# A change to a kernel

A Trainium2 kernel in raw Bass for eight cores. Each change is traced through the code before it is run; then its result is given, and at the end why.

## The inputs

From the reference program:

~~~python
kernel_name = 'mk_conv_seq_d4_conv_nchw512_r4_8c0bff'
~~~

The reference program's inputs, by name, type and shape, before any split over the cores:

~~~text
x: float32 [16, 128, 16, 16]
L0_conv_lpu_w: float32 [128, 1, 3, 3]
L0_conv_qkv_w: float32 [384, 128]
L0_conv_out_w: float32 [128, 128]
L0_conv_cpb_w1: float32 [128, 2]
L0_conv_cpb_w2: float32 [16, 128]
L0_conv_logits_scale: float32 [16, 1, 1]
L0_conv_gamma1: float32 [128]
L0_conv_beta1: float32 [128]
L0_conv_gamma2: float32 [128]
L0_conv_beta2: float32 [128]
L0_conv_pw1_w: float32 [512, 128]
L0_conv_dw_w: float32 [512, 1, 3, 3]
L0_conv_pw2_w: float32 [128, 512]
L0_conv_sr_scale: float32 []
L0_conv_sr_bias: float32 []
L0_conv_rs1: float32 [128]
L0_conv_rs2: float32 [128]
L1_conv_w1s: float32 [32, 128, 1, 1]
L1_conv_w1a: float32 [32, 32, 1, 1]
L1_conv_w2s: float32 [32, 32, 3, 3]
L1_conv_w2a: float32 [32, 32, 3, 3]
L1_conv_w3s: float32 [128, 32, 1, 1]
L1_conv_w3a: float32 [128, 128, 1, 1]
L1_conv_g1: float32 [32]
L1_conv_b1: float32 [32]
L1_conv_m1: float32 [32]
L1_conv_v1: float32 [32]
L1_conv_g2: float32 [32]
L1_conv_b2: float32 [32]
L1_conv_m2: float32 [32]
L1_conv_v2: float32 [32]
L1_conv_g3: float32 [128]
L1_conv_b3: float32 [128]
L1_conv_m3: float32 [128]
L1_conv_v3: float32 [128]
L2_conv_q1_w: float32 [64, 128]
L2_conv_q1_b: float32 [64]
L2_conv_bn1_g: float32 [64]
L2_conv_bn1_b: float32 [64]
L2_conv_bn1_m: float32 [64]
L2_conv_bn1_v: float32 [64]
L2_conv_q2_w: float32 [32, 64]
L2_conv_q2_b: float32 [32]
L2_conv_bn2_g: float32 [32]
L2_conv_bn2_b: float32 [32]
L2_conv_bn2_m: float32 [32]
L2_conv_bn2_v: float32 [32]
L2_conv_p1_w: float32 [64, 64]
L2_conv_p1_b: float32 [64]
L2_conv_fus_w: float32 [128, 128, 3, 3]
L2_conv_fus_b: float32 [128]
L2_conv_bn3_g: float32 [128]
L2_conv_bn3_b: float32 [128]
L2_conv_bn3_m: float32 [128]
L2_conv_bn3_v: float32 [128]
L2_conv_gamma: float32 [1]
L3_conv_Wq: float32 [128, 128]
L3_conv_bq: float32 [128]
L3_conv_Wk: float32 [128, 128]
L3_conv_bk: float32 [128]
L3_conv_Wv: float32 [128, 128]
L3_conv_bv: float32 [128]
L3_conv_Wo: float32 [128, 128]
L3_conv_bo: float32 [128]
~~~

## The kernel

This version passes the check below. Parts that the changes do not touch are left out, as marked.

~~~python
import math
from contextlib import ExitStack
import numpy as np
import concourse.bass as bass
from concourse import mybir
F32 = mybir.dt.float32
BF16 = mybir.dt.bfloat16
I32 = mybir.dt.int32
ALU = mybir.AluOpType
ACT = mybir.ActivationFunctionType
AX = mybir.AxisListType
CORES = 8
IMAGES, C, H, W = 16, 128, 16, 16
B = IMAGES // CORES
PX = H * W
NPX = B * PX
PH, PW = H + 2, W + 2
TAPS, CENTRE = 9, 4
NH, HD = 16, 8
WS, SHIFT = 8, 4
WT = WS * WS
HG = 4
RG = NH // HG
PAIR = 2 * WT
HID = 4 * C
HC = HID // C
DENSE, DEPTH = ((0, 1), (0, 1)), ((2, 3), (2, 3))
SPARSE = [0]
for depth in DEPTH:
# ... lines 30 to 35 stand in the diff
CPB = SIDE ** 2
P1 = 32
GR = 4
OS = P1 // GR
C2, C4 = C // 2, C // 4
TXW = C2 + C + C4
EW = C + C4
KX = 3
LN_EPS, BN_EPS, NORM_MIN = 8e-8, 1e-5, 1e-12
ROOT2 = float(np.float32(math.sqrt(2.0)))
PAR = ["lpu"] * TAPS + ["g1", "b1", "g2", "b2", "rs1", "rs2", "srs", "srb", "ls"] \
    + ["v"] * 6 + ["g"] * 6 + ["m"] * 6 + ["b"] * 6 + ["cb"] * 6 + ["p1b", "gamma", "bq", "bk", "bo", "bv"]
COL = {name: PAR.index(name) for name in PAR}
BNS = 6
RAWW = P1 + KX * P1 + C
ACT_OS = (1, 4, 6)
ACT_OUT = {o for i, o in enumerate(P1 * j + k for k in range(P1) for j in range(GR)) if i * 13 % 32 < 13}
PACKS = {
    "early": [("par", len(PAR)), ("ident", C), ("cw2", NH)],
    "attn": [("wqkv", 3 * C), ("same_head", C), ("headmask", HG), ("raw", RAWW)],
    "ffn": [("wo", C), ("pw1", HID), ("dwc", HC * TAPS), ("pw2", HC * C)],
    "adder": [("w1a", OS), ("w2a", TAPS * OS), ("w3a", C), ("sel8", OS * P1), ("sel32", 2 * P1 - 1), ("half8", P1), ("half32", C), ("fold", C)],
    "late": [("q1", C2), ("fus", TAPS * C), ("l3", 4 * C)],
}
WIDTH = {pack: sum(n for _, n in parts) for pack, parts in PACKS.items()}
INPUTS = {"x": (B, C, PX), "cpb": (2, C + CPB), "mask": (C - WT, 2 * PAIR + NH * WT), "dw": (len(DENSE[0]) * TAPS * C,), "narrow": (C2, KX * C4 + C2), **{p: (C, n) for p, n in WIDTH.items()}}
class Chain:
    def __init__(self, eng, sem):
        self.eng, self.sem, self.n = eng, sem, 0
    def mark(self, ins):
        self.n += 1
        ins.then_inc(self.sem, 1)
        return self.n
    def wait(self, n=None):
        self.eng.wait_ge(self.sem, self.n if n is None else n)
# ... lines 71 to 73 left out
def build(nc, dram, out):
    ctx = ExitStack()
    with ctx:
        def sb(name, shape, dt=F32):
            return ctx.enter_context(nc.sbuf_tensor(name, shape, dt))
        def sem(name):
            return ctx.enter_context(nc.semaphore(name))
        tiles = {p: sb(f"{p}_pack", [C, n]) for p, n in WIDTH.items()}
        part = {}
        for p, parts in PACKS.items():
            at = 0
            for name, n in parts:
# ... lines 86 to 93 left out
        sel8 = part["sel8"].rearrange("p (s o) -> p s o", s=OS)
        q1, l3 = part["q1"], part["l3"]
        fus = part["fus"].rearrange("p (t o) -> p t o", t=TAPS)
# ... lines 97 to 99 left out
        ffw = sb("ffw", [C, len(DENSE[0]), TAPS, C])
        narrow = sb("narrow", [C2, KX * C4 + C2])
        q2, p1 = narrow[:, 0:KX * C4], narrow[:, KX * C4:KX * C4 + C2]
        diag = sb("diag", [C, TAPS, C])
# ... lines 104 to 112 left out
        n1a, n2a, n3a = sb("n1a", [C, OS]), sb("n2a", [C, TAPS * OS]), sb("n3a", [C, C])
        w2_sum, half_w1, half_w2, half_w3 = sb("w2_sum", [C, OS]), sb("half_w1", [C, P1]), sb("half_w2", [C, P1]), sb("half_w3", [C, C])
# ... lines 115 to 137 left out
        products = sb("products", [C, B, TAPS, H, W])
# ... lines 139 to 142 left out
        parts = sb("parts", [C, B, PX])
# ... lines 144 to 151 left out
        py1 = sb("py1", [C2 + 1, B, PX])
        mix = sb("mix", [C2 + 1, C2 + C4])
# ... lines 154 to 156 left out
        e_out = sb("e_out", [C2, B, EW])
# ... lines 158 to 160 left out
        x5 = sb("x5", [C, B, PX])
        q_s, k_s, vw = qn, kn, xw
        low3, sum4, rec4 = sb("low3", [C, B, 2]), sb("sum4", [C, B, 2]), sb("rec4", [C, B, 2])
        pix, pix_t = (t[:].rearrange("p b (h n) -> p b h n", h=2) for t in (qk_sq, qk_raw))
        result = sb("result", [C, B, PX])
        PB = ctx.enter_context(nc.psum_tensor("PB", [C, 8, NPX], F32))
        early_in, cpb_in, attn_in, ffn_in, adder_in, late_in, narrow_in, tab_out, pos_in, mask_in, stored = (
            sem(n) for n in ("early_in", "cpb_in", "attn_in", "ffn_in", "adder_in", "late_in", "narrow_in", "tab_out", "pos_in", "mask_in", "stored"))
        dw_in = [sem(f"dw_in{m}") for m in DENSE[0]]
        x_in = [sem(f"x_in{b}") for b in range(B)]
        dve_own, act_own, pool_own = sem("dve_own"), sem("act_own"), sem("pool_own")
        zeroed, ls_dve, diag_dve, diag_act, gate_pe, gate_dve, tab_pe, tab_act, ident_pool, sd_act, halves_dve, pw2_act, pw2m_act, ffw_pool, b2_pe, b2_act, \
            wvo_pe, wvo_act, maskl_pool, zeros_pool = (sem(n) for n in (
                "zeroed", "ls_dve", "diag_dve", "diag_act", "gate_pe", "gate_dve", "tab_pe", "tab_act", "ident_pool", "sd_act", "halves_dve", "pw2_act", "pw2m_act",
                "ffw_pool", "b2_pe", "b2_act", "wvo_pe", "wvo_act", "maskl_pool", "zeros_pool"))
        ls_act, t3_act, xw_pool, raw2_dve, wide_pool, x4p_pool, py2_pool = (sem(n) for n in ("ls_act", "t3_act", "xw_pool", "raw2_dve", "wide_pool", "x4p_pool", "py2_pool"))
        pad_act, lpu_pe, x1_act, x1_dve, selt_pe, qk_pe, qk_dve, v_pe, sq_act, nrm_pe, nrm_act, rnorm_dve, rnorm_pe, kn_dve, qbd_dve, qn_dve, qbd_act, vbd_act, score_pe, top_dve, sub_pe, exp_act, \
            prob_dve, pv_pe, ot_act, ot_dve, mean_dve, proj_pe = (sem(n) for n in (
                "pad_act", "lpu_pe", "x1_act", "x1_dve", "selt_pe", "qk_pe", "qk_dve", "v_pe", "sq_act", "nrm_pe", "nrm_act", "rnorm_dve", "rnorm_pe", "kn_dve", "qbd_dve", "qn_dve", "qbd_act", "vbd_act", "score_pe",
                "top_dve", "sub_pe", "exp_act", "prob_dve", "pv_pe", "ot_act", "ot_dve", "mean_dve", "proj_pe"))
        lsq_act, var_pe, sd1_act, res_act, x2_dve, hid_pe, hid_act, dense_pe, sums_dve, h2_act, h2_dve, y_pe = (sem(n) for n in (
# ... lines 182 to 189 stand in the diff
            attn_dve, gw_pe, gw_act, fus_pe, x5_act = (sem(n) for n in (
                "q1_pe", "py1_act", "fold_pe", "mix_dve", "q2_pe", "py2_act", "turn_pe", "tx_dve", "mixed_pe", "mixed_dve", "mixed_act", "energy_pe", "eout_dve",
                "eout_act", "fine_pe", "low_dve", "exp2_act", "attn_dve", "gw_pe", "gw_act", "fus_pe", "x5_act"))
        qk3_pe, vw_pe, q3_act, k3_dve, vw_dve, score3_pe, low3_dve, exp3_act, pix_dve, turn3_pe, pt_act, pt_dve, out3_pe, res_dve = (sem(n) for n in (
            "qk3_pe", "vw_pe", "q3_act", "k3_dve", "vw_dve", "score3_pe", "low3_dve", "exp3_act", "pix_dve", "turn3_pe", "pt_act", "pt_dve", "out3_pe", "res_dve"))
        def col(name, k=0, n=C):
            return par[0:n, COL[name] + k:COL[name] + k + 1]
        def bn(ap, k, lo=0, hi=C):
            return ap[lo:hi, k:k + 1]
        def inside(t, b):
            return t[:, b, 1:1 + H, 1:1 + W]
        def shifted(t, b, tap):
            return t[:, b, tap // KX:tap // KX + H, tap % KX:tap % KX + W]
        def rows(ap):
            return ap.rearrange("p (y x) -> p y x", y=H)
        def window_pair(b, p):
            base = x1[:, b, :]
            return bass.AP(base.tensor, base.offset + p * WS * W + SHIFT, [list(base.ap[0]), [WS, 2], [W, WS], [1, WS]])
        def bank(b, k):
            return PB[:, 4 * b + k]
        def by_head(b, p):
            return PB[:, 4 * b:4 * b + 4, 256 * p:256 * p + 256]
        def mixed(b):
            return PB[:, 4 * b + 3, 0:2 * (C2 + C4)].rearrange("p (h n) -> p h n", h=2)
        def energy(b):
            return PB[0:C2, 4 * b + 3, PX:PX + EW]
        def fine(b):
            return PB[:, 4 * b + 3, NPX - C4:NPX]
        taps = [CENTRE] + [t for t in range(TAPS) if t != CENTRE]
        DIAG_ACT = (1, 3, 5, 7)
        units = [(1, b, os) for b in range(B) for os in range(OS)] + [(2, t, os) for t in range(TAPS) for os in range(OS)] \
            + [(3, 0, P1 * j + k) for k in range(P1) for j in range(GR)]
        VECTOR, SCALAR = range(2)
        def engine(layer, u):
            return SCALAR if (u in ACT_OUT if layer == 3 else u in ACT_OS) else VECTOR
        count = [0, 0]
        numbered = []
        for unit in units:
            e = engine(unit[0], unit[2])
            numbered.append((*unit, e, count[e]))
            count[e] += 1
        def layer_units(layer, e, b=None):
            return [(tap, u, i) for l, tap, u, on, i in numbered if l == layer and on == e and (b is None or tap == b)]
        def spread_table(eng, y):
            return eng.dma_start(posraw[y * WS:y * WS + WS, :].rearrange("p (h n) -> p h n", h=NH), postab[:, :, (WS - 1 - y) * WS:(WS - 1 - y) * WS + WT])
        def summed(eng, layer, b=B - 1):
            for e, used in ((VECTOR, used_dve), (SCALAR, used_act)):
                eng.wait_ge(used, 1 + max(i for l, tap, _, on, i in numbered if on == e and l == layer and (l > 1 or tap == b)))
# ... lines 238 to 261 left out
        def _(pool):
            own = Chain(pool, pool_own)
            pool.memset(zeros[:, :], 0.0).then_inc(zeros_pool, 1)
            pool.memset(xp[:], 0.0).then_inc(zeroed, 1)
            for cell, value in ((eps_bn, BN_EPS), (eps_ln, LN_EPS), (one, 1.0), (junk, 1.0)):
                pool.memset(cell, value).then_inc(zeroed, 1)
            pool.memset(mean_w, 1.0 / C).then_inc(zeroed, 1)
            pool.wait_ge(early_in, 16)
            pool.tensor_copy(ident_b[:, :], ident).then_inc(ident_pool, 1)
            pool.tensor_scalar(bias_keys[0:WT].rearrange("k p (w i) -> k (p w) i", w=2), ident[0:WT, 0:WT].unsqueeze(1).to_broadcast([WT, 4, WT]), 16.0, None, ALU.mult).then_inc(ident_pool, 1)
            pool.wait_ge(gate_dve, 1)
            pool.memset(vbd[:], 0.0).then_inc(zeroed, 1)
            for b in range(B):
                if b == 0:
                    pool.wait_ge(x1_act, 2)
                else:
                    pool.wait_ge(x1_dve, 1)
                for p in range(2):
                    pool.tensor_copy(xw[:, b, p].rearrange("p (w y x) -> p w y x", w=2, y=WS), window_pair(b, p)).then_inc(xw_pool, 1)
            pool.wait_ge(attn_in, 16)
            pool.wait_ge(ls_act, 1)
# ... lines 283 to 288 stand in the diff
            def fuse(m):
                pool.tensor_tensor(ffw[:, m], ffw[:, m], pw1[:, C * m:C * m + C].unsqueeze(1).to_broadcast([C, TAPS, C]), ALU.mult).then_inc(ffw_pool, 1)
            centre(0)
            pool.wait_ge(ffn_in, 16)
            pool.wait_ge(score_pe, 1)
            fuse(0)
            centre(1)
            pool.wait_ge(sums_dve, 1)
            fuse(1)
            pool.wait_ge(raw2_dve, 1)
            pool.tensor_copy(shift1[:, :].rearrange("p (g o) -> p g o", g=GR), raw2[:, 0:P1].unsqueeze(1).to_broadcast([C, GR, P1])).then_inc(wide_pool, 1)
            for g in range(GR):
                pool.tensor_copy(shift2[:, :, P1 * g:P1 * g + P1], raw2[0:KX * P1, P1:P1 + KX * P1].rearrange("p (t o) -> p t o", t=KX)).then_inc(wide_pool, 1)
            pool.tensor_scalar(q_bias, col("bq"), float(C) ** -0.5, None, ALU.mult).then_inc(ffw_pool, 1)
            for b in range(B):
                pool.wait_ge(x4_act, b + 1)
                pool.tensor_copy(inside(x4p, b), rows(x4[:, b])).then_inc(x4p_pool, 1)
            pool.wait_ge(x4p_pool, B)
            for b in range(B):
                pool.wait_ge(py2_act, b + 1)
                for k in range(KX):
                    if b + k:
                        pool.wait_ge(py2_pool, KX * b + k)
                    lo, at = C4 * k, 2 + PW + 1 - k
                    dst = py2[lo:lo + C4, b, at:at + H * PW].rearrange("p (y x) -> p y x", x=PW)[:, :, 0:W]
                    pool.tensor_copy(dst, rows(py2_row[lo:lo + C4, b])).then_inc(py2_pool, 1)
        @block.scalar
        def _(act):
# ... lines 317 to 325 left out
            act.wait_ge(zeroed, 1)
            act.copy(inside(xp, 0), rows(x_raw[:, 0])).then_inc(pad_act, 1)
            act.wait_ge(tab_pe, 1)
            got = PB[0:NH, 3, 0:CPB]
            shifts = bass.AP(got.tensor, got.offset, [list(got.ap[0]), [1, WS], [SIDE, SIDE], [1, WS]])
            act.activation(tabs[:, :].rearrange("h (k r x) -> h k r x", k=WS, x=WS)[:, ::-1], shifts, ACT.Sigmoid).then_inc(tab_act, 1)
            act.wait_ge(zeroed, 6)
            act.activation(bn_sd, par[:, COL["v"]:COL["v"] + BNS], ACT.Sqrt, bias=eps_bn).then_inc(sd_act, 1)
            act.wait_ge(lpu_pe, 1)
            act.copy(x1[:, 0, 0:PX], PB[:, 0, 0:PX]).then_inc(x1_act, 1)
            act.copy(x1[:, 0, PX:PX + SHIFT], PB[:, 0, 0:SHIFT]).then_inc(x1_act, 1)
# ... lines 337 to 348 left out
            def values(b):
                for p in range(2):
                    base = vbd[:, 2 * b + p]
                    dst = bass.AP(base.tensor, base.offset, [list(base.ap[0]), [HG * P1, RG], [P1 + HD, HG], [1, HD]])
                    act.copy(dst, PB[:, 6, PX * b + C * p:PX * b + C * p + C].rearrange("k (r h d) -> k r h d", r=RG, h=HG)).then_inc(vbd_act, 1)
            def exps(b):
                for r in range(RG):
                    act.wait_ge(sub_pe, RG * b + r + 1)
                    act.activation(prob[:, b, r].rearrange("k p h i -> k (p h i)"), bank(b, r), ACT.Exp).then_inc(exp_act, 1)
            def residual(b):
                act.activation(res[:, b], x1[:, b, 0:PX], ACT.Identity, bias=col("b1"), scale=col("rs1")).then_inc(res_act, 1)
            def reorder(eng, b, half):
                dst = ot[:, b, (1 - half) * C:(1 - half) * C + C].rearrange("c (i p t) -> c p i t", i=4, p=2)
                return eng(dst, bank(b, 1 + half)[:, 0:C].rearrange("c (p i t) -> c p i t", p=2, i=4))
            act.wait_ge(zeroed, 7)
# ... lines 364 to 385 left out
            act.copy(y_bias, bank(0, 0)[:, NPX - 1:NPX]).then_inc(b2_act, 1)
            act.wait_ge(pv_pe, 2)
            reorder(act.copy, 0, 0).then_inc(ot_act, 1)
            act.activation(junk, junk, ACT.Sqrt)
            def norm1(b):
                act.wait_ge(proj_pe, b + 1)
                act.activation(ln_sq[:, b], bank(b, 3)[:, 0:PX], ACT.Square).then_inc(lsq_act, 1)
                act.wait_ge(var_pe, b + 1)
                act.activation(ln_r[:, b], bank(b, 0)[:, 0:2], ACT.Sqrt, bias=eps_ln).then_inc(sd1_act, 1)
                act.activation(normed[:, b], bank(b, 3)[:, 0:PX], ACT.Copy, scale=col("g1")).then_inc(lnt1_act, 1)
            def hidden(b):
                act.wait_ge(zeroed, 9)
                for i, m in enumerate(DEPTH[b]):
                    act.wait_ge(hid_pe, SPARSE[b] + i + 1)
                    act.copy(inside(hid, SPARSE[b] + i), rows(bank(b, m)[:, 0:PX])).then_inc(hid_act, 1)
# ... lines 401 to 403 left out
            def squared_relu(b, m):
                act.wait_ge(dense_pe, sum(len(d) for d in DENSE[0:b]) + m + 1)
                own.link(act.activation(h2[:, m, b], bank(b, m)[:, 0:PX], ACT.Relu))
                act.activation(h2[:, m, b], h2[:, m, b], ACT.Square).then_inc(h2_act, 1)
            def norm2(b):
                act.wait_ge(y_pe, b + 1)
                act.activation(ln_sq[:, b], bank(b, 2)[:, 0:PX], ACT.Square, bias=y_bias).then_inc(ysq_act, 1)
                act.wait_ge(yvar_pe, b + 1)
                act.activation(ln_r[:, b], bank(b, 1)[:, 0:2], ACT.Sqrt, bias=eps_ln).then_inc(ysd_act, 1)
                act.activation(normed[:, b], bank(b, 2)[:, 0:PX], ACT.Identity, bias=y_bias).then_inc(lnt2_act, 1)
            norm1(0)
            act.wait_ge(pv_pe, 4)
            reorder(act.copy, 1, 0).then_inc(ot_act, 1)
# ... lines 417 to 425 left out
            squared_relu(1, 0)
            def distance(src, bias, i):
                if i >= ACT_SLOTS:
                    act.wait_ge(used_act, i - ACT_SLOTS + 1)
                slot = act_slot[:, i % ACT_SLOTS]
                slot = slot.rearrange("p (b y x) -> p b y x", b=B, y=H) if len(src.shape) == 4 else slot
                slot = slot.rearrange("p (b n) -> p b n", b=B) if len(src.shape) == 3 else slot
                act.activation(slot[:, 0:PX] if len(src.shape) == 2 else slot, src, ACT.Abs, bias=bias, scale=0.5).then_inc(unit_act, 1)
            def first_units(b):
                for _, os, i in layer_units(1, SCALAR, b):
                    distance(t1[:, PX * b:PX * b + PX], n1a[:, os:os + 1], i)
            def first_relu(b):
                act.wait_ge(fold1_pe, b + 1)
                act.activation(a1x[:, b, 1:1 + H], rows(PB[0:KX * P1, 4 * b + 1, 0:PX]), ACT.Relu, bias=bn(bn_bias, 0, 0, KX * P1),
                               scale=bn(bn_nscale, 0, 0, KX * P1)).then_inc(a1_act, 1)
            act.wait_ge(zeroed, 11)
            act.wait_ge(c1_pe, 1)
            act.copy(t1[:, 0:PX], bank(0, 0)[:, 0:PX]).then_inc(t1_act, 1)
            act.wait_ge(halves_dve, 1)
            act.wait_ge(t1_act, 1)
# ... lines 446 to 451 stand in the diff
            act.wait_ge(c2_pe, 1)
            act.copy(inside(t2p, 0), rows(bank(0, 2)[:, 0:PX])).then_inc(t2_act, 1)
            first_relu(1)
            act.wait_ge(wvo_pe, 1)
            act.copy(wvo[:, :], PB[:, 7, 0:C]).then_inc(wvo_act, 1)
            act.activation(o_bias, PB[:, 7, C:C + 1], ACT.Identity, bias=col("bo")).then_inc(wvo_act, 1)
            act.wait_ge(t2_act, 1)
            act.wait_ge(t2_dve, 1)
# ... lines 460 to 471 stand in the diff
                act.wait_ge(sum3_dve, b + 1)
                act.activation(x4[:, b], sum3[:, b], ACT.Relu, bias=bn(bn_bias, 2)).then_inc(x4_act, 1)
            for b in range(B):
                act.wait_ge(q1_pe, b + 1)
                act.activation(py1[0:C2, b], PB[0:C2, 4 * b, 0:PX], ACT.Relu, bias=bn(bn_bias, 3, 0, C2), scale=bn(bn_scale, 3, 0, C2)).then_inc(py1_act, 1)
            act.wait_ge(mixed_pe, 2)
            act.copy(tx[:, 1, :, 0:C2], mixed(1)[:, :, 0:C2]).then_inc(mixed_act, 1)
            act.activation(tx[:, 1, :, C2 + C:TXW], mixed(1)[:, :, C2:C2 + C4], ACT.Relu).then_inc(mixed_act, 1)
            for b in range(B):
                act.wait_ge(q2_pe, b + 1)
                act.activation(py2_row[:, b], PB[0:KX * C4, 4 * b, PX:2 * PX], ACT.Relu, bias=bn(bn_bias, 4, 0, KX * C4), scale=bn(bn_scale, 4, 0, KX * C4)).then_inc(py2_act, 1)
            act.wait_ge(energy_pe, 2)
            act.activation(e_out[:, 1], energy(1), ACT.Identity, bias=col("p1b", 0, C2)).then_inc(eout_act, 1)
            for b in range(B):
                act.wait_ge(low_dve, b + 1)
                act.activation(attn[:, b], fine(b), ACT.Exp, bias=low[:, b:b + 1], scale=-1.0, accum_out=esum[:, b:b + 1]).then_inc(exp2_act, 1)
            for b in range(B):
                act.wait_ge(gw_pe, b + 1)
                act.copy(gw[:, b], PB[0:KX * C4, 4 * b + 1, 0:KX * C]).then_inc(gw_act, 1)
            for b in range(B):
# ... lines 492 to 500 left out
            for b in range(B):
                act.wait_ge(turn3_pe, b + 1)
                act.copy(pix_t[:, b, 0], PB[:, 4 * b + 3, 0:PX]).then_inc(pt_act, 1)
        @block.vector
        def _(dve):
# ... lines 506 to 509 left out
            for t in range(TAPS):
# ... lines 511 to 515 left out
            dve.wait_ge(zeroed, 1)
# ... lines 517 to 520 left out
            for k, t in enumerate(taps):
                tap = shifted(xp, 1, t)
                own.link(dve.scalar_tensor_tensor(acc, tap, col("lpu", t), acc if k else tap, ALU.mult, ALU.add))
# ... lines 524 to 534 left out
            def normalise(b):
                dve.wait_ge(rnorm_pe, 1)
                dve.wait_ge(qk_dve, b + 1)
                for k, (to, done) in enumerate(((qn, qn_dve), (kn, kn_dve))):
# ... lines 539 to 563 left out
            def halves():
                dve.wait_ge(adder_in, 16)
                own.mark(dve.tensor_scalar(n1a[:, :], w1a, -0.5, None, ALU.mult))
                own.link(dve.tensor_tensor(half_w1[:, :].rearrange("p (g s) -> p g s", g=GR), half8.rearrange("p (g s) -> p g s", g=GR),
                                           w1a.unsqueeze(1).to_broadcast([C, GR, OS]), ALU.mult))
                dve.sem_inc(halves_dve, 1)
            def halves_second():
                own.mark(dve.tensor_scalar(n2a[:, :], w2a, -0.5, None, ALU.mult))
                own.link(dve.tensor_reduce(w2_sum[:, :], w2a.rearrange("p (t s) -> p s t", t=TAPS), AX.X, ALU.add))
                dve.tensor_tensor(half_w2[:, :].rearrange("p (g s) -> p g s", g=GR), half8.rearrange("p (g s) -> p g s", g=GR),
                                  w2_sum[:, :].unsqueeze(1).to_broadcast([C, GR, OS]), ALU.mult).then_inc(halves_dve, 1)
# ... lines 575 to 602 left out
            def reorder(b):
                dve.wait_ge(pv_pe, 2 * b + 2)
                dst = ot[:, b, 0:C].rearrange("c (i p t) -> c p i t", i=4, p=2)
                dve.tensor_copy(dst, bank(b, 2)[:, 0:C].rearrange("c (p i t) -> c p i t", p=2, i=4)).then_inc(ot_dve, 1)
# ... lines 607 to 612 left out
            def norm1_end(b):
                dve.wait_ge(rep1_pe, b + 1)
                dve.wait_ge(lnt1_act, b + 1)
                own.link(dve.tensor_tensor(normed[:, b], normed[:, b], bank(b, 0)[:, 0:PX], ALU.mult))
                dve.wait_ge(res_act, b + 1)
                dve.wait_ge(zeroed, 8)
                dve.tensor_tensor(inside(x2p, b), rows(normed[:, b]), rows(res[:, b]), ALU.add).then_inc(x2_dve, 1)
            def depthwise(b, some):
                dve.wait_ge(hid_act, SPARSE[b] + len(DEPTH[b]))
                for k in some:
                    for i, m in enumerate(DEPTH[b]):
                        tap, acc = shifted(hid, SPARSE[b] + i, taps[k]), conv[:, SPARSE[b] + i]
                        if k:
                            own.wait(own.n - len(DEPTH[b]) + 1)
                        own.mark(dve.scalar_tensor_tensor(acc, tap, dwc[:, m, taps[k]:taps[k] + 1], acc if k else tap, ALU.mult, ALU.add))
                if TAPS - 1 in some:
                    own.wait()
                    for i, m in enumerate(DEPTH[b]):
                        acc = conv[:, SPARSE[b] + i]
                        dve.scalar_tensor_tensor(rows(h2[:, m, b]), acc, 0.0, acc, ALU.max, ALU.mult).then_inc(h2_dve, 1)
            def norm2(b):
                dve.wait_ge(ysd_act, b + 1)
                dve.reciprocal(ln_r[:, b], ln_r[:, b]).then_inc(rec2_dve, 1)
            def norm2_end(b):
                dve.wait_ge(rep2_pe, b + 1)
                dve.wait_ge(lnt2_act, b + 1)
                own.link(dve.tensor_tensor(normed[:, b], normed[:, b], bank(b, 1)[:, 0:PX], ALU.mult))
# ... lines 640 to 649 left out
            probabilities(0, range(2))
            row_sums(1)
            reorder(0)
            head_total(1)
            head_reciprocal(1)
            norm1(0)
            probabilities(1, range(0, 1))
            norm1_end(0)
            probabilities(1, range(1, 2))
            reorder(1)
            depthwise(0, range(0, DEPTH_CUTS[0]))
            norm1(1)
            depthwise(0, range(*DEPTH_CUTS))
            norm1_end(1)
            depthwise(0, range(DEPTH_CUTS[1], TAPS))
            depthwise(1, range(0, LATE_CUTS[0]))
            signs()
            halves()
            norm2(0)
            depthwise(1, range(*LATE_CUTS))
            norm2_end(0)
# ... lines 671 to 678 stand in the diff
                dve.tensor_copy(mix[C2:C2 + 1, C2:C2 + C4], PB[C2:C2 + 1, 3, 0:C4]).then_inc(mix_dve, 1)
            def distance(src, w, i):
                if i >= DVE_SLOTS:
                    dve.wait_ge(used_dve, i - DVE_SLOTS + 1)
                slot = dve_slot[:, i % DVE_SLOTS]
                slot = slot.rearrange("p (b y x) -> p b y x", b=B, y=H) if len(src.shape) == 4 else slot
                dve.tensor_scalar(slot[:, 0:PX] if len(src.shape) == 2 and src.shape[-1] == PX else slot, src, w, None, ALU.max).then_inc(unit_dve, 1)
# ... lines 686 to 694 stand in the diff
                dve.memset(a1x[2 * P1:3 * P1, b, 1:1 + H, W - 1:W], 0.0).then_inc(edge_dve, 1)
            dve.wait_ge(zeroed, 11)
# ... lines 697 to 703 stand in the diff
            dve.wait_ge(c1_pe, 2)
            dve.tensor_copy(t1[:, PX:2 * PX], bank(1, 0)[:, 0:PX]).then_inc(t1_dve, 1)
# ... lines 706 to 714 stand in the diff
            dve.wait_ge(t2_act, 1)
            dve.wait_ge(t2_dve, 1)
# ... lines 717 to 724 stand in the diff
            dve.wait_ge(t3_act, 1)
            for _, o, i in layer_units(3, VECTOR):
                distance(t3[:, :], w3a[:, o:o + 1], i)
            summed(dve, 3)
            for b in range(B):
                dve.scalar_tensor_tensor(sum3[:, b], PB[:, 3, PX * b:PX * b + PX], bn(bn_nscale, 2), x3[:, b], ALU.mult, ALU.add).then_inc(sum3_dve, 1)
            for b in range(B):
                dve.wait_ge(turn_pe, b + 1)
                dve.tensor_copy(tx[:, b, :, C2:C2 + C], PB[:, 4 * b + 1, 0:2 * C].rearrange("p (h n) -> p h n", h=2)).then_inc(tx_dve, 1)
            dve.wait_ge(mixed_pe, 1)
            dve.tensor_copy(tx[:, 0, :, 0:C2], mixed(0)[:, :, 0:C2]).then_inc(mixed_dve, 1)
            dve.tensor_scalar(tx[:, 0, :, C2 + C:TXW], mixed(0)[:, :, C2:C2 + C4], 0.0, None, ALU.max).then_inc(mixed_dve, 1)
            dve.wait_ge(energy_pe, 1)
            dve.tensor_scalar(e_out[:, 0], energy(0), col("p1b", 0, C2), None, ALU.add).then_inc(eout_dve, 1)
            for b in range(B):
                dve.wait_ge(fine_pe, b + 1)
                dve.tensor_reduce(low[:, b:b + 1], fine(b), AX.X, ALU.min).then_inc(low_dve, 1)
            for b in range(B):
                dve.wait_ge(exp2_act, b + 1)
                own.link(dve.reciprocal(erec[:, b:b + 1], esum[:, b:b + 1]))
# ... lines 745 to 766 left out
        def _(pe):
            mm = pe.matmul
            def keep_warm(k, count, held=False):
                for _ in range(count):
                    mm(PB[:, k], zeros[:, 0:C], zeros[:, :], start=not held, stop=not held, skip_group_check=True)
            pe.wait_ge(zeros_pool, 1)
            keep_warm(0, 9)
            pe.wait_ge(cpb_in, 16)
            mm(PB[:, 7, 0:CPB], cw1, table, start=True, stop=True).then_inc(gate_pe, 1)
            pe.wait_ge(diag_dve, TAPS - len(DIAG_ACT))
            pe.wait_ge(diag_act, len(DIAG_ACT))
            pe.wait_ge(pad_act, 1)
            for k, t in enumerate(taps):
                ins = mm(PB[:, 0, 0:PX], diag[:, t], shifted(xp, 0, t), start=k == 0, stop=k == TAPS - 1)
# ... lines 781 to 820 left out
            def biases(b, r):
                for p in range(2):
                    mm(bank(b, r)[:, 256 * p:256 * p + 256], bias_keys[:, p], posraw[:, 256 * r:256 * r + 256], start=p == 0, stop=False, skip_group_check=True)
            def score(b):
# ... lines 825 to 827 left out
                for p in range(2):
                    for r in range(RG):
                        for half in range(2):
                            lo, at = P1 * r, C * p + WT * half
                            ins = mm(PB[WT * half:WT * half + WT, 4 * b + r, 256 * p:256 * p + 256], kn[lo:lo + P1, b, at:at + WT], qbd[lo:lo + P1, b, :, at:at + WT],
                                     start=False, stop=False, tile_position=(lo, WT * half), skip_group_check=True)
                ins.then_inc(score_pe, 1)
            def less_maximum(b):
                pe.wait_ge(top_dve, 2 * b + 2)
                for r in range(RG):
                    mm(bank(b, r), ident_b[:, :], top[:, b].unsqueeze(2).to_broadcast([PAIR, 2, HG, WT]), start=False, stop=False, skip_group_check=True).then_inc(sub_pe, 1)
# ... lines 839 to 849 left out
            def project(b):
                pe.wait_ge(ot_act, b + 1)
                pe.wait_ge(ot_dve, b + 1)
                for e in range(2):
                    mm(bank(b, 3)[:, C * e:C * e + C], ot[:, b, e::2], wo, start=e == 0, stop=False, skip_group_check=True)
                pe.wait_ge(mean_dve, b + 1)
                for e in range(2):
                    ins = mm(bank(b, 3)[:, C * e:C * e + C], ot_sum[:, b, e:e + 1].to_broadcast([C, C]), wo_mean[:, :], start=False, stop=e == 1, skip_group_check=True)
                ins.then_inc(proj_pe, 1)
            def variance(b, k, ready, done):
                pe.wait_ge(ready, b + 1)
                for h in range(2):
                    ins = mm(bank(b, k)[:, h:h + 1], ln_sq[:, b, C * h:C * h + C], mean_w, start=True, stop=True)
                ins.then_inc(done, 1)
            def spread(b, k, ready, done):
                pe.wait_ge(ready, b + 1)
                for h in range(2):
                    ins = mm(bank(b, k)[:, C * h:C * h + C], ln_r[:, b, h:h + 1].to_broadcast([C, C]), ident, start=True, stop=True)
                ins.then_inc(done, 1)
# ... lines 869 to 887 left out
            keep_warm(3, 8)
            pe.wait_ge(pw2m_act, HC)
            for m in range(HC):
                ins = mm(bank(0, 0)[:, NPX - 1:NPX], pw2m[:, m], col("srb"), start=m == 0, stop=m == HC - 1)
            ins.then_inc(b2_pe, 1)
            keep_warm(3, 4)
            less_maximum(1)
            keep_warm(3, 5)
            attend(0, 0)
            attend(0, 1)
            keep_warm(3, 4)
            project(0)
            keep_warm(1, 3)
            variance(0, 0, lsq_act, var_pe)
            keep_warm(1, 3)
            spread(0, 0, rec1_dve, rep1_pe)
            attend(1, 0)
            def hidden(b):
                pe.wait_ge(x2_dve, b + 1)
                for m in DEPTH[b]:
                    mm(bank(b, m)[:, 0:PX], pw1[:, C * m:C * m + C], inside(x2p, b), start=True, stop=True).then_inc(hid_pe, 1)
            def dense(b, m, some):
                pe.wait_ge(ffw_pool, m + 1)
                for t in some:
                    ins = mm(bank(b, m)[:, 0:PX], ffw[:, m, t], shifted(x2p, b, t), start=t == 0, stop=t == TAPS - 1, skip_group_check=True)
                if TAPS - 1 in some:
                    ins.then_inc(dense_pe, 1)
            def second(b, some):
                pe.wait_ge(hid_act, SPARSE[b + 1])
                for m in some:
                    if m in DENSE[b]:
                        pe.wait_ge(h2_act, sum(len(d) for d in DENSE[0:b]) + m + 1)
                    else:
                        pe.wait_ge(h2_dve, sum(len(d) for d in DEPTH[0:b + 1]))
                    ins = mm(bank(b, 2)[:, 0:PX], pw2c[:, m], h2[:, m, b], start=m == SECOND[0], stop=m == SECOND[-1])
                if SECOND[-1] in some:
                    ins.then_inc(y_pe, 1)
            shift3 = raw2[0:P1, P1 + KX * P1:RAWW]
            ones = one.to_broadcast([C, NPX])
            started = set()
            def add(where, g, sel, src, n=NPX, at=0):
# ... lines 929 to 936 stand in the diff
                        j = u // P1
                        ins = mm(PB[P1 * j:P1 * j + P1, 3], sel32[:, P1 - 1 - u % P1:2 * P1 - 1 - u % P1], slot, start=False, stop=False,
                                 tile_position=(0, P1 * j), skip_group_check=True)
                    elif l == 2:
                        ins = add(4, k % GR, sel8[:, u], slot)
                    else:
                        ins = add(4 * b + 3, k % GR, sel8[:, u], slot[:, 0:PX], PX)
                    ins.then_inc(used_act if on else used_dve, 1)
# ... lines 945 to 957 stand in the diff
                    ins = mm(rows(PB[P1 * dx:P1 * dx + P1, 4 * b + 1, 0:PX])[:, :, at:at + n], fold[:, 0:P1], rows(parts[:, b])[:, :, src:src + n], start=True, stop=True,
                             tile_position=(0, P1 * dx), skip_group_check=True)
                ins.then_inc(fold1_pe, 1)
            def shift_second(b):
                pe.wait_ge(edge_dve, 2 * b + 2)
# ... lines 963 to 970 stand in the diff
            attend(1, 1)
            dense(0, 0, range(1, DENSE_CUTS[0]))
            project(1)
            dense(0, 0, range(*DENSE_CUTS))
            variance(1, 0, lsq_act, var_pe)
            dense(0, 0, range(DENSE_CUTS[1], TAPS))
            spread(1, 0, rec1_dve, rep1_pe)
            dense(0, 1, range(0, HIDDEN_CUT))
            hidden(1)
            dense(0, 1, range(HIDDEN_CUT, TAPS))
            dense(1, 0, range(0, NORM2_CUTS[0]))
            second(0, SECOND)
            dense(1, 0, range(*NORM2_CUTS))
            variance(0, 1, ysq_act, yvar_pe)
            dense(1, 0, range(NORM2_CUTS[1], TAPS))
            spread(0, 1, rec2_dve, rep2_pe)
            dense(1, 1, range(0, SHIFT_CUT))
            pe.wait_ge(wide_pool, 1 + GR)
            shift_first(0)
            dense(1, 1, range(SHIFT_CUT, TAPS))
            pe.wait_ge(b2_act, 1)
# ... lines 992 to 1029 stand in the diff
            mm(PB[:, 3], half_t3[:, :], a2[:].rearrange("p b n -> p (b n)"), start=False, stop=False, skip_group_check=True)
            gather(3)
            pe.wait_ge(narrow_in, 16)
            def own_taps(b, some):
                for t in some:
                    mm(PB[:, 4 * b + 2, 0:PX], fus[:, t], shifted(x4p, b, t), start=t == 0, stop=False, skip_group_check=True)
            for b in range(B):
                pe.wait_ge(x4_act, b + 1)
                mm(PB[0:C2, 4 * b, 0:PX], q1, x4[:, b], start=True, stop=True).then_inc(q1_pe, 1)
            for b in range(B):
                for h in range(2):
                    ins = pe.transpose(PB[:, 4 * b + 1, C * h:C * h + C], x4[:, b, C * h:C * h + C], ident)
                ins.then_inc(turn_pe, 1)
            for b in range(B):
                pe.wait_ge(py1_act, b + 1)
                for h in range(2):
                    ins = mm(mixed(b)[:, h], py1[:, b, C * h:C * h + C], mix[:, :], start=True, stop=True, skip_group_check=True)
                ins.then_inc(mixed_pe, 1)
            for b in range(B):
                mm(PB[0:KX * C4, 4 * b, PX:2 * PX], q2, py1[0:C2, b], start=True, stop=True).then_inc(q2_pe, 1)
            for b in range(B):
                pe.wait_ge(tx_dve, b + 1)
                pe.wait_ge(mixed_dve if b == 0 else mixed_act, 2)
                for h in range(2):
                    ins = mm(energy(b), tx[:, b, h, 0:C2], tx[:, b, h, C2:TXW], start=h == 0, stop=h == 1)
# ... lines 1055 to 1091 left out
            keep_warm(2, 6)
# ... lines 1093 to 1105 left out
def layout(a):
# ... lines 1107 to 1120 left out
    cols = list(l0("lpu_w").reshape(C, TAPS).T)
# ... lines 1122 to 1128 left out
    out_of = grp[:, None] * OS + np.arange(OS)[None]
    w1a = l1("w1a").reshape(P1, P1)[out_of, ch[:, None]]
    w2a = l1("w2a").reshape(P1, P1, TAPS)[out_of, ch[:, None]].transpose(0, 2, 1).reshape(C, TAPS * OS)
# ... lines 1132 to 1150 left out
    half8 = np.where((grp[:, None] == outs // OS) & np.array([o % OS not in ACT_OS for o in outs])[None], -0.5, 0.0)
    half32 = np.broadcast_to(np.array([0.0 if o in ACT_OUT else -0.5 for o in range(C)]), (C, C))
    got = {
# ... lines 1154 to 1156 left out
        "wo": l0("out_w").T, "pw1": l0("pw1_w").T, "dwc": l0("dw_w").reshape(HC, C, TAPS).transpose(1, 0, 2).reshape(C, HC * TAPS),
        "pw2": l0("pw2_w").T.reshape(HC, C, C).transpose(1, 0, 2).reshape(C, HC * C),
        "w1a": w1a, "w2a": w2a, "w3a": turned(l1("w3a")), "sel8": (outs[None, None] == out_of[:, :, None]).reshape(C, OS * P1),
        "sel32": np.broadcast_to(np.arange(2 * P1 - 1) == P1 - 1, (C, 2 * P1 - 1)), "half8": half8, "half32": half32, "fold": ch[:, None] == ch[None],
        "q1": l2("q1_w").T, "fus": l2("fus_w").reshape(C, C, TAPS).transpose(1, 2, 0).reshape(C, TAPS * C),
        "l3": np.concatenate([l3("Wq").T, l3("Wk").T, l3("Wv"), l3("Wo").T], 1)}
    packs = {p: np.concatenate([np.asarray(got[n], np.float32) for n, _ in parts], 1) for p, parts in PACKS.items()}
    return {**packs, "mask": np.concatenate([keys.reshape(C - WT, 2 * PAIR), queries.reshape(C - WT, NH * WT)], 1), "cpb": np.concatenate([l0("cpb_w1").T, tab.T], 1), "dw": l0("dw_w").reshape(HC, C, TAPS)[list(DENSE[0])].transpose(0, 2, 1).ravel(),
            "narrow": np.concatenate([np.tile(l2("q2_w").T, (1, KX)), l2("p1_w").T], 1)}
def kernel(**inputs):
# ... lines 1167 to 1175 left out
    r = run(nc, per_core, core_ids=list(range(CORES)))
    return np.concatenate([r.results[c]["out"] for c in range(CORES)], 0).reshape(IMAGES, C, H, W)
~~~

## The check

Each version is built for the chip and then run in the instruction-level simulator with its race detector on. The run must end, and the outputs must be finite and agree with the reference within bounds. A version can fail by a data race, a semaphore race, a deadlock, NaN or inf, wrong values, a read of memory that it has not written, or a refusal by the build. The simulator fills memory that was never written with NaN and refuses most reads of bytes that still belong to an earlier tile.

## Change 1, to the kernel above

~~~diff
--- before.py
+++ after.py
@@ -30,6 +30,7 @@
     SPARSE.append(SPARSE[-1] + len(depth))
 DENSE_CUTS, HIDDEN_CUT, DEPTH_CUTS = (4, 6), 2, (3, 5)
 NORM2_CUTS, LATE_CUTS, SHIFT_CUT = (4, 7), (6, 8), 5
+AHEAD, SUMS_AHEAD = 4, 5
 SECOND = (0, 2, 3, 1)
 BIASES_FIRST = 3
 SIDE = 2 * WS - 1
@@ -182,8 +183,8 @@
             "lsq_act", "var_pe", "sd1_act", "res_act", "x2_dve", "hid_pe", "hid_act", "dense_pe", "sums_dve", "h2_act", "h2_dve", "y_pe"))
         rec1_dve, rep1_pe, lnt1_act, rec2_dve, rep2_pe, lnt2_act = (sem(n) for n in ("rec1_dve", "rep1_pe", "lnt1_act", "rec2_dve", "rep2_pe", "lnt2_act"))
         ysq_act, yvar_pe, ysd_act, yres_act, x3_dve = (sem(n) for n in ("ysq_act", "yvar_pe", "ysd_act", "yres_act", "x3_dve"))
-        c1_pe, t1_act, t1_dve, parts_dve, fold1_pe, a1_act, edge_dve, c2_pe, t2_act, t2_dve, fold2_pe, a2_act, c3_pe, t3_dve, sum3_dve, x4_act = (
-            sem(n) for n in ("c1_pe", "t1_act", "t1_dve", "parts_dve", "fold1_pe", "a1_act", "edge_dve", "c2_pe", "t2_act", "t2_dve", "fold2_pe", "a2_act",
+        c1_pe, t1_act, t1_dve, parts_dve, parts_act, fold1_pe, a1_act, edge_dve, c2_pe, t2_act, t2_dve, fold2_pe, a2_act, c3_pe, t3_dve, sum3_dve, x4_act = (
+            sem(n) for n in ("c1_pe", "t1_act", "t1_dve", "parts_dve", "parts_act", "fold1_pe", "a1_act", "edge_dve", "c2_pe", "t2_act", "t2_dve", "fold2_pe", "a2_act",
                              "c3_pe", "t3_dve", "sum3_dve", "x4_act"))
         unit_dve, unit_act, used_dve, used_act = (sem(n) for n in ("unit_dve", "unit_act", "used_dve", "used_act"))
         q1_pe, py1_act, fold_pe, mix_dve, q2_pe, py2_act, turn_pe, tx_dve, mixed_pe, mixed_dve, mixed_act, energy_pe, eout_dve, eout_act, fine_pe, low_dve, exp2_act, \
@@ -283,6 +284,10 @@
             pool.tensor_scalar(maskl, headmask, lscale, None, ALU.mult).then_inc(maskl_pool, 1)
             for t in (x2p, hid, a1x, t2p, x4p, py2):
                 pool.memset(t[:], 0.0).then_inc(zeroed, 1)
+            pool.wait_ge(zeroed, 13)
+            pool.memset(py1[C2:C2 + 1], 1.0).then_inc(zeroed, 1)
+            pool.memset(mix[C2:C2 + 1, 0:C2], 0.0).then_inc(zeroed, 1)
+            pool.wait_ge(zeroed, 15)
             def centre(m):
                 pool.wait_ge(dw_in[m], 16)
                 own.link(pool.tensor_scalar(ffw[:, m, CENTRE], ffw[:, m, CENTRE], 1.0, None, ALU.add))
@@ -446,6 +451,8 @@
             first_units(0)
             squared_relu(1, 1)
             norm2(1)
+            summed(act, 1, 0)
+            act.copy(parts[:, 0], bank(0, 3)[:, 0:PX]).then_inc(parts_act, 1)
             first_relu(0)
             act.wait_ge(t1_dve, 1)
             first_units(1)
@@ -460,12 +467,14 @@
             for tap, os, i in layer_units(2, SCALAR):
                 distance(t2p[:, :, tap // KX:tap // KX + H, tap % KX:tap % KX + W], n2a[:, tap * OS + os:tap * OS + os + 1], i)
             act.activation(junk, junk, ACT.Exp)
+            summed(act, 2)
+            act.copy(parts[:, 1], PB[:, 4, PX:2 * PX]).then_inc(parts_act, 1)
             for b in range(B):
                 act.wait_ge(fold2_pe, b + 1)
                 act.activation(a2[:, b], PB[0:P1, 5 + b, 0:PX], ACT.Relu, bias=bn(bn_bias, 1, 0, P1), scale=bn(bn_nscale, 1, 0, P1)).then_inc(a2_act, 1)
             act.wait_ge(c3_pe, 1)
             act.copy(t3[:, 0:PX], PB[:, 0, 0:PX]).then_inc(t3_act, 1)
-            act.wait_ge(t3_dve, 1)
+            act.wait_ge(c3_pe, 2)
             for _, o, i in layer_units(3, SCALAR):
                 distance(PB[:, 0:B, 0:PX], n3a[:, o:o + 1], i)
             for b in range(B):
@@ -671,8 +680,6 @@
             depthwise(1, range(LATE_CUTS[1], TAPS))
             def mixer():
                 dve.wait_ge(narrow_in, 16)
-                dve.memset(py1[C2:C2 + 1], 1.0).then_inc(mix_dve, 1)
-                dve.memset(mix[C2:C2 + 1, 0:C2], 0.0).then_inc(mix_dve, 1)
                 dve.tensor_copy(mix[0:C2, 0:C2], p1).then_inc(mix_dve, 1)
                 dve.wait_ge(fold_pe, 1)
                 dve.tensor_tensor(mix[0:C2, C2:C2 + C4], q2[:, 0:C4], PB[0:C2, 3, 0:C4], ALU.mult).then_inc(mix_dve, 1)
@@ -686,9 +693,6 @@
             def first_units(b):
                 for _, os, i in layer_units(1, VECTOR, b):
                     distance(t1[:, PX * b:PX * b + PX], w1a[:, os:os + 1], i)
-            def first_sums(b):
-                summed(dve, 1, b)
-                dve.tensor_copy(parts[:, b], bank(b, 3)[:, 0:PX]).then_inc(parts_dve, 1)
             def edges(b):
                 dve.wait_ge(a1_act, b + 1)
                 dve.memset(a1x[0:P1, b, 1:1 + H, 0:1], 0.0).then_inc(edge_dve, 1)
@@ -697,7 +701,6 @@
             dve.wait_ge(t1_act, 1)
             first_units(0)
             batch_norms()
-            first_sums(0)
             norm2(1)
             norm2_end(1)
             edges(0)
@@ -706,9 +709,10 @@
             dve.wait_ge(t1_dve, 1)
             first_units(1)
             halves_second()
-            first_sums(1)
+            summed(dve, 1, 1)
+            dve.tensor_copy(parts[:, 1], bank(1, 3)[:, 0:PX]).then_inc(parts_dve, 1)
+            edges(1)
             mixer()
-            edges(1)
             halves_third()
             dve.wait_ge(c2_pe, 2)
             dve.tensor_copy(inside(t2p, 1), rows(bank(1, 2)[:, 0:PX])).then_inc(t2_dve, 1)
@@ -717,8 +721,7 @@
             for tap, os, i in layer_units(2, VECTOR):
                 distance(t2p[:, :, tap // KX:tap // KX + H, tap % KX:tap % KX + W], w2a[:, tap * OS + os:tap * OS + os + 1], i)
             summed(dve, 2)
-            for b in range(B):
-                dve.tensor_copy(parts[:, b], PB[:, 4, PX * b:PX * b + PX]).then_inc(parts_dve, 1)
+            dve.tensor_copy(parts[:, 0], PB[:, 4, 0:PX]).then_inc(parts_dve, 1)
             dve.wait_ge(c3_pe, 2)
             dve.tensor_copy(t3[:, PX:2 * PX], PB[:, 1, 0:PX]).then_inc(t3_dve, 1)
             dve.wait_ge(t3_dve, 1)
@@ -929,8 +932,9 @@
                 lo, first = P1 * g, (where, g) not in started
                 started.add((where, g))
                 return mm(PB[lo:lo + P1, where, at:at + n], sel, src, start=first, stop=False, tile_position=(0, lo), skip_group_check=True)
-            def gather(layer, b=None):
-                for k, (l, tap, u, on, i) in enumerate(v for v in numbered if v[0] == layer and (b is None or v[1] == b)):
+            def gather(layer, b=None, lo=0, hi=None):
+                chosen = [v for v in numbered if v[0] == layer and (b is None or v[1] == b)]
+                for k, (l, tap, u, on, i) in list(enumerate(chosen))[lo:hi]:
                     pe.wait_ge(unit_act if on else unit_dve, i + 1)
                     slot = act_slot[:, i % ACT_SLOTS] if on else dve_slot[:, i % DVE_SLOTS]
                     if l == 3:
@@ -945,13 +949,13 @@
             def shift_first(b):
                 pe.wait_ge(x3_dve, b + 1)
                 mm(bank(b, 0)[:, 0:PX], shift1[:, :], x3[:, b], start=True, stop=True).then_inc(c1_pe, 1)
-            def first_layer(b):
+            def first_layer(b, count=OS):
                 pe.wait_ge(t1_act if b == 0 else t1_dve, 1)
                 add(4 * b + 3, 0, half8, t1[:, PX * b:PX * b + PX], PX)
                 add(4 * b + 3, 1, half_w1[:, :], ones[:, 0:PX], PX)
-                gather(1, b)
+                gather(1, b, 0, count)
             def fold_first(b):
-                pe.wait_ge(parts_dve, b + 1)
+                pe.wait_ge(parts_act if b == 0 else parts_dve, 1)
                 for dx in range(KX):
                     at, src = max(0, 1 - dx), max(0, dx - 1)
                     n = W - abs(dx - 1)
@@ -963,8 +967,8 @@
                 for dy in range(KX):
                     ins = mm(bank(b, 2)[:, 0:PX], shift2[:, dy], a1x[:, b, dy:dy + H], start=dy == 0, stop=dy == KX - 1)
                 ins.then_inc(c2_pe, 1)
-            def second_sums(b):
-                for t in range(TAPS):
+            def second_sums(b, some):
+                for t in some:
                     add(4, t % GR, half8, t2p[:, b, t // KX:t // KX + H, t % KX:t % KX + W], PX, PX * b)
             hidden(0)
             dense(0, 0, range(0, 1))
@@ -992,38 +996,43 @@
             second(1, SECOND)
             pe.wait_ge(halves_dve, 1)
             pe.wait_ge(adder_in, 16)
-            first_layer(0)
+            first_layer(0, AHEAD)
             variance(1, 1, ysq_act, yvar_pe)
+            gather(1, 0, AHEAD)
+            spread(1, 1, rec2_dve, rep2_pe)
             fold_first(0)
-            spread(1, 1, rec2_dve, rep2_pe)
+            keep_warm(0, 1)
+            shift_first(1)
             mm(PB[0:C2, 3, 0:C4], bn(bn_scale, 4, 0, C4).to_broadcast([C4, C2]), ident[0:C4, 0:C4], start=True, stop=True, tile_position=(0, 0))
             mm(PB[C2:C2 + P1, 3, 0:C4], bn(bn_bias, 4, 0, C4).to_broadcast([C4, P1]), ident[0:C4, 0:C4], start=True, stop=True, tile_position=(0, C2),
                skip_group_check=True).then_inc(fold_pe, 1)
-            keep_warm(0, 2)
-            shift_first(1)
             shift_second(0)
             first_layer(1)
             for g in range(GR - 1):
                 add(4, g, zeros[:, 0:P1], zeros[:, :])
             pe.wait_ge(halves_dve, 2)
             add(4, 3, half_w2[:, :], ones)
+            pe.wait_ge(t2_act, 1)
+            second_sums(0, range(0, SUMS_AHEAD))
             fold_first(1)
+            second_sums(0, range(SUMS_AHEAD, TAPS))
             pe.wait_ge(late_in, 16)
             mm(PB[:, 7, 0:C], l3[:, 2 * C:3 * C], l3[:, 3 * C:4 * C], start=True, stop=True)
             mm(PB[:, 7, C:C + 1], l3[:, 3 * C:4 * C], col("bv"), start=True, stop=True).then_inc(wvo_pe, 1)
-            pe.wait_ge(t2_act, 1)
-            second_sums(0)
             shift_second(1)
             pe.wait_ge(halves_dve, 3)
-            pe.wait_ge(mix_dve, 5)
+            pe.wait_ge(zeroed, 15)
+            pe.wait_ge(mix_dve, 3)
             mm(PB[:, 3], half_w3[:, :], ones, start=True, stop=False, skip_group_check=True)
             keep_warm(0, 1)
             pe.wait_ge(t2_dve, 1)
-            second_sums(1)
+            second_sums(1, range(TAPS))
             gather(2)
-            for b in range(B):
-                pe.wait_ge(parts_dve, B + b + 1)
+            keep_warm(2, 2)
+            for b in range(B):
+                pe.wait_ge(parts_dve if b == 0 else parts_act, 2)
                 mm(PB[0:P1, 5 + b, 0:PX], fold[:, 0:P1], parts[:, b], start=True, stop=True).then_inc(fold2_pe, 1)
+            keep_warm(2, 2)
             for b in range(B):
                 pe.wait_ge(a2_act, b + 1)
                 mm(PB[:, b, 0:PX], shift3, a2[:, b], start=True, stop=True).then_inc(c3_pe, 1)
~~~

### Trace

1. The hunks, in order.
- `AHEAD, SUMS_AHEAD = 4, 5`: split points for PE work.
- New semaphore `parts_act`.
- Pool: memsets of `py1[64]` and `mix[64, 0:64]` (C2 = 64), `zeroed` 14 and 15, with two self waits.
- ACT: `summed(act, 1, 0)`, then a copy of bank 3 into `parts[:, 0]`.
- ACT: `summed(act, 2)`, then a copy of bank 4, columns 256:512, into `parts[:, 1]`; the wait before layer 3 becomes `c3_pe` 2.
- DVE: two memsets leave `mixer`; `first_sums` goes; `edges(1)` moves before `mixer()`; the layer 2 copy covers only `parts[:, 0]`.
- PE: `gather` takes `lo, hi`, `first_layer` takes a count, `fold_first` picks its semaphore, and `second_sums` takes a range.
- PE schedule: spread before fold, `shift_first(1)` earlier, split sums, `mix_dve` 3 with `zeroed` 15, and `keep_warm(2, 2)` twice.

2. `zeroed`: xp gives 1, four cells 5, `mean_w` 6, vbd 7, and six tiles 13. The new Pool memsets give 14 and 15. `pool.wait_ge(zeroed, 13)` is met by Pool's own earlier work. Earlier waits of 7, 8, 9 and 11 keep their meaning. The new memsets are in SBUF at partition 64, which is legal for Pool. ACT writes `py1[0:C2]`, and DVE writes `mix[0:C2]` and `mix[64, 64:96]`, all disjoint from the memsets. PE waits for `zeroed` 15 long before `mixed`. This closes.

3. `mix_dve`: its remaining increments are the copy of p1, the tensor_tensor and the last copy, so 3. `pe.wait_ge(mix_dve, 3)` matches, and it keeps PE from overwriting bank 3 while the mixer reads it.

4. First layer, image 0. `gather(1, 0, 0, 4)` takes os 0..3, so DVE units 0, 1, 2 and ACT unit 0. The rest is `list(enumerate(chosen))[4:]`. Enumerate precedes the slice, so k stays 4..7 and the column group k % 4 is unchanged. `started` still gives one start per group: groups 0 and 1 by half8 and half_w1, groups 2 and 3 by units 2 and 3. `variance(1, 1)` between the halves writes bank 5, while the open sums are in bank 3. The Trainium skill's PSUM page limits a start's clear to its bank and quadrants, so those sums survive.

5. Could the split deadlock? ACT finishes `first_units(0)` (os 1, 4, 6) before `norm2(1)` gives `ysq_act`. Its third unit needs at most a used count of 3 - ACT_SLOTS; the first four units supply one. Two slots suffice. The slot constant is in left-out lines, and only a single slot would block. ACT then waits for `yvar_pe` 2, given before the rest of the gather. `summed(act, 1, 0)` waits for `used_dve` 5 and `used_act` 3. PE supplies these after variance without needing a later ACT instruction. No cycle.

6. `first_relu(0)` reads `bn_bias` and `bn_nscale`. Formerly `fold1_pe` came after `parts_dve`, which followed `batch_norms()`. Does anything order that now? `fold_first(0)` waits only for `parts_act`. However, `spread(1, 1, rec2_dve, rep2_pe)` now precedes it on PE and waits for `rec2_dve` 2. That increment is on the reciprocal in DVE `norm2(1)`, after `batch_norms()`. The skill states that the VectorE queue is strict FIFO, and matmuls complete in program order. The chain runs batch_norms, rec2_dve, spread, fold1_pe, ACT. The moved spread closes it. The fold matrices reading bn values come later on PE as well.

7. DVE side: `norm2(1)` needs `ysd_act` 2 and `norm2_end(1)` needs `rep2_pe` 2, neither depending on `parts_act`. `edges(0)` needs `a1_act` 1, after `fold_first(0)`, whose input ACT supplies independently. `shift_first(1)` waits for `x3_dve` 2. The line that gives it is left out; by the visible order it belongs with `norm2_end(1)`, before `edges(0)`. It writes bank 4. `keep_warm(0, 1)` writes bank 0, already read because PE waited for `t1_act`.

8. Image 1: `second_sums(0, range(0, 5))` and `range(5, 9)` cover all nine taps once. `t2_act` 1 needs `c2_pe` 1 from `shift_second(0)` and ACT's `first_units(1)`, both served by earlier PE work. `fold_first(1)` waits for `parts_dve` 1, now DVE's first increment. The following `edges(1)` waits for `a1_act` 2, which needs that fold and ACT's earlier work. `mixer()` then needs `fold_pe`, issued long before, and `halves_third` follows. PE needs `halves_dve` 3 only after `shift_second(1)`. No cycle.

9. Layer 2 sums: `summed` waits for the last used counts of both streams on each reader. PE's `fold_first(0)` and `fold_first(1)` precede those gathers, so rewriting `parts` is ordered after the old reads. DVE's count reaches 2 for image 0 and ACT's count reaches 2 for image 1, as `pe.wait_ge(parts_dve if b == 0 else parts_act, 2)` asks. Each semaphore has one producer, so no count mixes engines.

10. `keep_warm(2, 2)` writes bank 2. Its last reader is ACT's t2 copy for image 0, and PE waited for `t2_act`. Image 1's t2 is in bank 6. Later `own_taps` restarts bank 2 with `start=t == 0`. Folding writes banks 5 and 6; bank 5's reader is ordered by `edge_dve` 4 and bank 6's by `t2_dve`. Closed.

11. Bank 4: ACT reads columns 256:512 and DVE reads 0:256 after the same used counts. Nothing orders the two reads. Bank 1: DVE's `tensor_copy(t3[:, PX:2 * PX], PB[:, 1, 0:PX])` starts at `c3_pe` 2. ACT's layer 3 `distance(PB[:, 0:B, 0:PX], ...)` now starts at the same count, where `t3_dve` formerly held it back. The Trainium skill's PSUM page says that on silicon two engines reading one bank and quadrant together raise a collision, and that the readers can get wrong data. This is a real hazard for a device.

12. Does step 11 alter the bytes of an instruction-level run? Both pairs are reads, and no writer is unordered with them: bank 4's last gather is awaited, and both c3 matmuls are counted by `c3_pe` 2. ACT does not read `t3`, so losing `t3_dve` drops no data dependence. A race over memory contents needs a write, and there is none. A check that also models read against read in one bank would refuse it. The printed code cannot settle which applies, so this remains the main risk.

13. Later reuse: PE's `turn` writes bank 1 and `q1` writes banks 0 and 4 after `x4_act`, which follows `sum3_dve` and ACT's own reads. DVE's t3 copy precedes `sum3_dve` in its FIFO. All closed.

14. Weighing: counts, accumulation groups and buffer reuse all hold. The riskiest new access is ACT's layer 3 read of bank 1 beside DVE's copy, whose data is covered by `act.wait_ge(c3_pe, 2)` though its bank is shared. The forecast is a pass, with a bank conflict as the alternative.

Verdict before the run: it passes the check (chance of passing: 62 in 100).

### Result

The version failed with a data race.

~~~text
PsumBankConflict: PSUM bank conflict (core 0): DVE READ(PB) and the earlier Activation READ(PB) both use PSUM bank 4, partitions 0-31, and nothing orders them: the earlier instruction is Activation instruction #123 and engine DVE is only synchronized with Activation instructions through #121.
Prior Instruction I-364 : ACT TensorCopy wait:S[used_act]>=33 out=[dt.float32@parts_set+256:[[512, 128], [1, 256]]] in=[dt.float32@PB_set+2304:[[4096, 128], [1, 256]]]  update:S[parts_act]++1
Current Instruction I-910 : DVE TensorCopy wait:S[used_act]>=33 out=[dt.float32@parts_set:[[512, 128], [1, 256]]] in=[dt.float32@PB_set+2048:[[4096, 128], [1, 256]]]  update:S[parts_dve]++1
~~~

## Trying a fix

Step 11 found both pairs. I-364 is ACT's `parts[:, 1]` copy (#123), I-910 is DVE's `parts[:, 0]` copy; both wait for `used_act` 33 and read bank 4. DVE knows ACT only through #121. Each pair needs one read to wait for the other, bank 1's included.

~~~diff
--- before.py
+++ after.py
@@ -469,4 +469,5 @@
             act.activation(junk, junk, ACT.Exp)
             summed(act, 2)
+            act.wait_ge(parts_dve, 2)
             act.copy(parts[:, 1], PB[:, 4, PX:2 * PX]).then_inc(parts_act, 1)
             for b in range(B):
@@ -475,5 +476,5 @@
             act.wait_ge(c3_pe, 1)
             act.copy(t3[:, 0:PX], PB[:, 0, 0:PX]).then_inc(t3_act, 1)
-            act.wait_ge(c3_pe, 2)
+            act.wait_ge(t3_dve, 1)
             for _, o, i in layer_units(3, SCALAR):
                 distance(PB[:, 0:B, 0:PX], n3a[:, o:o + 1], i)
~~~

`parts_dve` reaches 2 only with DVE's bank 4 copy, which needs no later ACT instruction, so ACT's copy follows it without a cycle. PE still folds image 0 first. `t3_dve` 1 puts the bank 1 copy before ACT's layer 3 reads and implies `c3_pe` 2. The remaining risk is an ordering in left-out lines, such as `x3_dve` or `batch_norms`, that the first error hid. A pass is likelier. Chance of passing: 85 in 100.

The patched version passed the check.

The pass confirms that the patched version meets the check; the patched version was not run on a chip. The patch cures the fault by giving each pair an order. It gives up the overlap of the two bank 4 copies and takes back the change's earlier start of ACT's layer 3 reads, while the split of the copies between the engines stays. No run reported the bank 1 pair or tested its hunk alone.

## Why change 1 failed

The deciding rule is that two engines may not access one PSUM bank and quadrant at once, reads included; the message applies it, and the Trainium skill's PSUM page states it. Before change 1 both bank 4 copies stood on DVE, one FIFO queue, and `act.wait_ge(t3_dve, 1)` guarded bank 1. A chip would be harmed when the reads overlap: the page reports `PSUM_COLLISION`, status 1004 and mostly wrong data for colliding readers.

The trace in hindsight. Step 11 holds: it found the pair and cited the rule. Step 12 then went wrong: "A race over memory contents needs a write, and there is none", followed by "The printed code cannot settle which applies". The page cited in step 11 counts reads against reads as collisions, with no writer needed, and the check runs with its race detector on. That was reason enough to forecast a failure before the run. Step 14's pass forecast rests on step 12.

Step 11's second pair, on bank 1, breaks the same rule. The first run stopped at bank 4, so it was not reported. The patched version does not have it, because it restores the wait on DVE's t3 copy.

To carry over. When a change splits the evacuation of one PSUM bank between ACT and DVE within the same 32-partition quadrants, or swaps a wait on the other reader for a wait on PE, look for an edge between the two readers themselves. Waits on the same producer count and disjoint columns do not provide one.
